# A change to a kernel

A Trainium2 kernel in raw Bass. Each change is traced through the code before it is run; then its result is given, and at the end why.

## The inputs

From the reference program:

~~~python
kernel_name = 'mk_seq_postln_d1_jaxref_r8_9eb48a'
~~~

The reference program's inputs, by name, type and shape:

~~~text
L0_attn_hidden_states: float32 [16, 256, 256]
L0_attn_qkv_w: float32 [6144, 256]
L0_attn_out_w: float32 [256, 2048]
L0_attn_gate_w: float32 [2048, 256]
L0_attn_norm_w: float32 [2048]
L0_ffn_gate_w: float32 [256, 64]
L0_ffn_bias: float32 [64]
L0_ffn_w_gate: float32 [64, 256, 96]
L0_ffn_w_up: float32 [64, 256, 96]
L0_ffn_w_down: float32 [64, 96, 256]
L0_ffn_ws_gate: float32 [256, 96]
L0_ffn_ws_up: float32 [256, 96]
L0_ffn_ws_down: float32 [96, 256]
~~~

## The kernel

This version passes the check below. Parts that the changes do not touch are left out, as marked.

~~~python
import concourse.bass as bass
from concourse import mybir
from contextlib import ExitStack
F32 = mybir.dt.float32
F16 = mybir.dt.float16
U32 = mybir.dt.uint32
ALU = mybir.AluOpType
ACT = mybir.ActivationFunctionType
P = 128
SEQS, T, HID = 16, 256, 256
TOK = SEQS * T
HEADS, HD = 32, 64
INNER = HEADS * HD
QH = 4
NQ = HEADS // QH
STEPS = SEQS * NQ
NT = T // P
NC = HID // P
QW, GW, OW = NC * 3 * 256, NC * 256, 2 * HID
PREP = QW + GW + OW
W_SCALE = 1024.0
EPS = 1e-5
EXP, TOPK, GROUPS, TOPG, FF = 64, 6, 8, 4, 96
CAP = 2 * ((2 * 128) * TOPK // EXP)
ROUTE_SCALE = 2.5
PAIRS = EXP // 2
ROW = HID + EXP
BANDS = 112
BAND = 64
NEG = -1e30
FAR = 8192.0
RING = 8
AHEAD = 6
OUTBUF = 4
PAIR_W = 2 * 2 * NC * FF + 2 * HID
FIN = 2
FINALS = TOK // P // FIN
FACT = 4
SH = 256
LN1_LINKS, ROUTE_LINKS, FIND_LINKS = 3, 14, 5
PARTS = 4
PART = NC * 256
EARLY = 3
def parts_split(quad, part):
    steps = PARTS + 1 if quad < EARLY else 2
    before = quad * (PARTS + 1) if quad < EARLY else EARLY * (PARTS + 1) + (quad - EARLY) * 2
    return before + (part + 1 if quad < EARLY else (1 if part < PARTS else steps))
def split_ranges(quad):
    return [(i * PART, (i + 1) * PART) for i in range(PARTS)] if quad < EARLY else [(0, PARTS * PART)]
def wait(eng, sem, value):
    if not (isinstance(value, int) and value <= 0):
        eng.wait_ge(sem, value)
def wait_apart(eng, passed, *waits):
    for sem, v in waits:
        wait(eng, sem, v)
    eng.sem_inc(passed, 1)
class Chain:
    def __init__(self, eng, sem, before, passed=None):
        self.eng, self.sem, self.before, self.n, self.passed = eng, sem, before, 0, passed
    def link(self, instruction):
        self.n += 1
        instruction.then_inc(self.sem, 1)
        if self.passed is None:
            self.eng.wait_ge(self.sem, self.before + self.n)
        else:
            wait_apart(self.eng, self.passed, (self.sem, self.before + self.n))
def block_kernel(nc, x, xT, wprep, normw, decay, eye, tri, w_router, bias2, w_shared, w_shared_down,
                 w_experts, w_down, slot_consts, out):
    grows = nc.dram_tensor("gather_rows", (TOK, ROW), F32, kind="Internal").ap()
    sums = nc.dram_tensor("sums", (2 * TOK + P, HID), F32, kind="Internal").ap()
    x_t = x.rearrange("(b t p) n -> b p t n", t=NT, p=P)
    xT_t = xT.rearrange("(c p) (b n) -> b p c n", p=P, b=SEQS)
    tiles = grows.rearrange("(j p) n -> j p n", p=P)[:, :, 0:HID]
    rows_t = grows.rearrange("(b t p) n -> b p t n", t=NT, p=P)
    with ExitStack() as ctx:
        def sb(name, shape, dt=F32):
            return ctx.enter_context(nc.sbuf_tensor(f"sb_{name}", shape, dt))
        def sem(name):
            return ctx.enter_context(nc.semaphore(name))
        W = sb("W", [P, 2 * NQ * (QW + GW)], F16)
# ... lines 81 to 83 left out
        D = sb("D", [P, NQ, QH * T])
        nw = sb("nw", [P, HEADS // 2])
        xs = sb("xs", [P, NC * T])
        xh = sb("xh", [P, 2 * NC * T], F16)
        xl = sb("xl", [P, 2 * NC * T], F16)
# ... lines 89 to 97 left out
        S = sb("S", [P, QH, T + P])
# ... lines 99 to 147 left out
        ids = sb("ids", [EXP, BAND])
        idsg = sb("idsg", [EXP, BAND])
        idss = sb("idss", [EXP, BAND])
        first = sb("first", [EXP, 1])
        slotc = sb("slotc", [EXP, 3 + PAIRS + BAND])
        pick, pairof, region, dummy = (slotc[:, 0:2], slotc[:, 2:2 + PAIRS], slotc[:, 2 + PAIRS:3 + PAIRS],
                                       slotc[:, 3 + PAIRS:3 + PAIRS + BAND])
        bandg = sb("bandg", [EXP, BANDS])
        bands = sb("bands", [EXP, BANDS])
        gidx = sb("gidx", [BANDS, PAIRS], U32)
        sidx = sb("sidx", [BANDS, PAIRS], U32)
        gcol = sb("gcol", [BANDS, RING], U32)
        scol = sb("scol", [BANDS, RING], U32)
        zeros = sb("zeros", [P, HID])
        flat = stage[:, :, :].rearrange("p s n -> p (s n)")
        at = [0]
        def carve(parts, bufs, n):
            at.append(at[-1] + bufs * n)
            return flat[0:parts, at[-2]:at[-1]].rearrange("p (s n) -> p s n", s=bufs)
        xg = carve(BANDS, RING, ROW)
        wo = carve(BANDS, OUTBUF, HID)
        xgT = carve(P, 2, NC * BANDS).rearrange("p s (c n) -> p s c n", c=NC)
        mhs, mh, mhT = carve(BANDS, 2, FF), carve(BANDS, 2, FF), carve(FF, 2, BANDS)
        shs = carve(FF, 2, P)
        W32 = W[:, :].bitcast(F32)
        D1 = D[:, :, :].rearrange("p q n -> p (q n)")
        shared_at = TOK // P * HID
        in_d = NQ * QH * T // PAIR_W
        ring = [D1[:, r * PAIR_W:(r + 1) * PAIR_W] for r in range(in_d)]
        ring += [W32[:, shared_at + r * PAIR_W:shared_at + (r + 1) * PAIR_W] for r in range(RING - in_d)]
        ring_gu = [s[:, 0:4 * NC * FF].rearrange("p (e c n) -> p e c n", e=2, c=NC) for s in ring]
        ring_d = [s[0:FF, 4 * NC * FF:PAIR_W].rearrange("p (e n) -> p e n", e=2) for s in ring]
        CHUNK = FIN * HID
        f0 = [D1[:, c * CHUNK:(c + 1) * CHUNK].rearrange("p (k n) -> p k n", k=FIN) for c in range(FINALS)]
        f1 = [W32[:, shared_at + c * CHUNK:shared_at + (c + 1) * CHUNK].rearrange("p (k n) -> p k n", k=FIN) for c in range(FINALS)]
        shared = W32[:, 0:shared_at].rearrange("p (t n) -> p t n", n=HID)
        fo = [shared[:, c * FIN:(c + 1) * FIN, :] for c in range(FINALS)]
        rest = W32[:, shared_at + (RING - in_d) * PAIR_W:]
        x1s = rest[:, 0:RING * HID].rearrange("p (s n) -> p s n", s=RING)
        a = RING * HID
        sxT = rest[:, a:a + 2 * NC * P].rearrange("p (s c n) -> p s c n", s=2, c=NC)
        a += 2 * NC * P
        sh = rest[0:FF, a:a + OUTBUF * P].rearrange("p (s n) -> p s n", s=OUTBUF)
        pQ, pK, pV, pG, pS0, pS1, pC, pO = [
            ctx.enter_context(nc.psum_tensor(n, [P, 512], F32))
            for n in ("pQ", "pK", "pV", "pG", "pS0", "pS1", "pC", "pO")]
        pT, pH, pHT, pDn = [pQ, pG], [pK, pS0], [pC, pO], [pV, pS1]
        s_dve_passed, s_pool_passed = sem("s_dve_passed"), sem("s_pool_passed")
        s_const = sem("s_const")
        s_init = sem("s_init")
        s_tri = sem("s_tri")
        s_nwin, s_nw = sem("s_nwin"), sem("s_nw")
        s_mhalf = sem("s_mhalf")
        s_part = [sem(f"s_part{i}") for i in range(PARTS)]
        s_stage = [sem(f"s_stage{i}") for i in range(2)]
        s_decay = [sem(f"s_decay{i}") for i in range(2)]
        s_wh, s_wl = sem("s_wh"), sem("s_wl")
        s_xin = sem("s_xin")
        s_xh = sem("s_xh")
        s_x = sem("s_x")
        s_xn = sem("s_xn")
        s_q, s_k, s_v, s_g = sem("s_q"), sem("s_k"), sem("s_v"), sem("s_g")
        s_qe, s_ke, s_ve, s_ge = sem("s_qe"), sem("s_ke"), sem("s_ve"), sem("s_ge")
        s_ql = sem("s_ql")
        s_q2 = sem("s_q2")
        s_k2 = sem("s_k2")
        s_S = sem("s_S")
        s_Sm = sem("s_Sm")
        s_C = sem("s_C")
        s_y = sem("s_y")
        s_yh, s_yl = sem("s_yh"), sem("s_yl")
        s_sq = sem("s_sq")
        s_acc = sem("s_acc")
        s_D = sem("s_D")
        s_oe = sem("s_oe")
        s_ss, s_sse = sem("s_ss"), sem("s_sse")
        s_rstd1 = sem("s_rstd1")
        s_ln1 = sem("s_ln1")
        s_z = sem("s_z")
        s_var, s_rstd2 = sem("s_var"), sem("s_rstd2")
        s_x1 = sem("s_x1")
        s_T, s_x1T = sem("s_T"), sem("s_x1T")
        s_r, s_th = sem("s_r"), sem("s_th")
        s_route = sem("s_route")
        s_mask, s_w = sem("s_mask"), sem("s_w")
        s_tile = [sem(f"s_tile{i}") for i in range(RING)]
        s_sho = sem("s_sho")
        s_cum, s_cume = sem("s_cum"), sem("s_cume")
        s_find = sem("s_find")
        s_rows = sem("s_rows")
        s_zero = sem("s_zero")
        s_ids, s_idp, s_idx = sem("s_ids"), sem("s_idp"), sem("s_idx")
        s_slots = sem("s_slots")
        s_gcol = sem("s_gcol")
        s_ring = [sem(f"s_ring{i}") for i in range(RING)]
        s_gath = [sem(f"s_gath{i}") for i in range(RING)]
        s_mT, s_xgT = sem("s_mT"), sem("s_xgT")
        s_mgu, s_mhs, s_mh = sem("s_mgu"), sem("s_mhs"), sem("s_mh")
        s_mht, s_mhT = sem("s_mht"), sem("s_mhT")
        s_md, s_wo = sem("s_md"), sem("s_wo")
        s_sc = sem("s_sc")
        s_fl = [sem(f"s_fl{i}") for i in range(FINALS)]
        s_fadd, s_fst, s_fag = sem("s_fadd"), sem("s_fst"), sem("s_fag")
        s_fv, s_frs, s_nm, s_fo, s_out = sem("s_fv"), sem("s_frs"), sem("s_nm"), sem("s_fo"), sem("s_out")
        block = ctx.enter_context(nc.Block())
        HALF = [(0, 64), (64, 128)]
        def has(g):
            return not isinstance(g, int) or 0 <= g < STEPS
        def sequences(eng, step):
            for q in range(NQ):
                step(0, q)
            with eng.Fori(1, SEQS) as b:
                for q in range(NQ):
                    step(b, q)
            for q in range(NQ):
                step(SEQS, q)
        def behind(b):
            return not (isinstance(b, int) and b == 0)
        @block.sync
        def _(sp):
            def load_weights(Q):
                if Q >= 2:
                    sp.wait_ge(s_wl, parts_split(Q - 2, PARTS))
                sp.dma_start(stage[:, Q % 2, :], wprep[Q]).then_inc(s_stage[Q % 2], 16)
            def load_decays(Q):
                sp.dma_start(D[:, Q, :], decay[Q]).then_inc(s_decay[Q % 2], 16)
            sp.dma_start(xs[:, :].rearrange("p (c n) -> p c n", c=NC), xT_t[0]).then_inc(s_xin, 16)
            for i in range(PARTS):
                sp.dma_start(stage[:, 0, i * PART:(i + 1) * PART], wprep[0][:, i * PART:(i + 1) * PART]).then_inc(s_part[i], 16)
            sp.dma_start(nw[:, :], normw).then_inc(s_nwin, 16)
            sp.dma_start(stage[:, 0, PARTS * PART:PREP], wprep[0][:, PARTS * PART:PREP]).then_inc(s_stage[0], 16)
            load_weights(1)
            load_decays(0)
            load_weights(2)
            load_decays(1)
            small = [(ident[:, :], eye), (triu32[:, :], tri), (wr[:, :, :], w_router), (b2[:, :, :], bias2),
                     (wsh[:, :, :], w_shared), (wsd[:, :], w_shared_down), (slotc[:, :], slot_consts)]
            sp.wait_ge(s_x, 1)
            sp.dma_start(xs[:, :].rearrange("p (c n) -> p c n", c=NC), xT_t[1]).then_inc(s_xin, 16)
            load_decays(2)
            for Q in range(3, NQ):
                load_weights(Q)
                load_decays(Q)
            for dst, src in small:
                sp.dma_start(dst, src).then_inc(s_const, 16)
            sp.wait_ge(s_init, 1)
            for i in range(2):
                sp.dma_start(sums[TOK * i:TOK * (i + 1), :].rearrange("(p k) n -> p (k n)", p=P).rearrange("p (r m) -> p r m", m=HID),
                             zeros[:, :].unsqueeze(1).broadcast_to([P, TOK // P, HID])).then_inc(s_zero, 16)
            sp.dma_start(sums[2 * TOK:2 * TOK + P, :], zeros[:, :]).then_inc(s_rows, 16)
            def sequence(b):
                if not (isinstance(b, int) and b == SEQS):
                    sp.wait_ge(s_x, b + 1)
                    ahead = (b + 1) % SEQS
                    sp.dma_start(xs[:, :].rearrange("p (c n) -> p c n", c=NC),
                                 xT_t[bass.ds(ahead, 1)].rearrange("o p c n -> (o p) c n")).then_inc(s_xin, 16)
                sp.wait_ge(s_z, b)
                sp.dma_start(xn[:, :, :], x_t[bass.ds(b - 1, 1)].rearrange("o p t n -> (o p) t n")).then_inc(s_xn, 16)
                sp.wait_ge(s_w, b)
                sp.dma_start(rows_t[bass.ds(b - 1, 1)].rearrange("o p t n -> (o p) t n"), xr[:, :, :]).then_inc(s_rows, 16)
            with sp.Fori(1, SEQS) as b:
                sequence(b)
            def load_pair(p, r):
                one = bass.ds(p, 1)
                sp.dma_start(ring[r][:, 0:4 * NC * FF], w_experts[one].rearrange("o p n -> (o p) n")).then_inc(s_ring[r], 16)
                sp.dma_start(ring[r][0:FF, 4 * NC * FF:PAIR_W], w_down[one].rearrange("o p n -> (o p) n")).then_inc(s_ring[r], 16)
            def load_tile(j, r):
                sp.dma_start(x1s[:, r, :], tiles[bass.ds(j, 1)].rearrange("o p n -> (o p) n")).then_inc(s_tile[r], 16)
            sp.wait_ge(s_g, STEPS)
            for r in range(in_d, RING):
                load_pair(r, r)
            sp.wait_ge(s_rows, 16 * SEQS)
            for r in range(RING):
                load_tile(r, r)
            sp.wait_ge(s_Sm, 2 * STEPS)
            for r in range(in_d):
                load_pair(r, r)
            sequence(SEQS)
            sp.wait_ge(s_rows, 16 * (SEQS + 1))
            with sp.Fori(0, PAIRS // RING - 1) as i:
                for r in range(RING):
                    before = RING * i + r
                    sp.wait_ge(s_md, before + 1)
                    load_pair(before + RING, r)
                    sp.wait_ge(s_sho, before + 1)
                    load_tile(before + RING, r)
            parts = [a.rearrange("(c k p) n -> c p k n", p=P, k=FIN) for a in (sums[0:TOK, :], sums[TOK:2 * TOK, :], out)]
            sp.wait_ge(s_sc, 16 * PAIRS)
            sp.wait_ge(s_sho, TOK // P)
            for c in range(FINALS):
                sp.dma_start(f0[c], parts[0][c]).then_inc(s_fl[c], 16)
                sp.dma_start(f1[c], parts[1][c]).then_inc(s_fl[c], 16)
            for c in range(FINALS):
                sp.wait_ge(s_fo, c + 1)
                sp.dma_start(parts[2][c], fo[c]).then_inc(s_out, 16)
            sp.wait_ge(s_out, 16 * FINALS)
        @block.tensor
        def _(pe):
            def group(dst, terms, **kw):
                for i, (a, m) in enumerate(terms):
                    last = nc.tensor.matmul(dst, a, m, start=(i == 0), stop=(i == len(terms) - 1), **kw)
                return last
            PASSES = [(0, 0), (1, 0), (0, 1)]
            def tokens(b, part, c, t0, n):
                at = (b % 2) * (NC * T) + (c * T + t0)
                return (xh, xl)[part][:, bass.ds(at, n)]
            def weights(part, q, col, n):
                return Wv[:, part, q, col:col + n]
            def transposed(b, q, bank, cols):
                for u in range(2):
                    last = group(bank[:, u * T:(u + 1) * T],
                                 [(weights(w, q, cols(c) + u * P, P), tokens(b, t, c, 0, T))
                                  for c in range(NC) for w, t in PASSES])
                return last
            def weights_split(b, q, part):
                if isinstance(b, int) and b == 0:
                    pe.wait_ge(s_wl, parts_split(q, part))
            def project_q(b, q, g):
                weights_split(b, q, 0)
                if q == 0:
                    pe.wait_ge(s_x, b + 1)
                wait(pe, s_qe, g)
                transposed(b, q, pQ, lambda c: c * 256).then_inc(s_q, 1)
            def project_k(b, q, g):
                weights_split(b, q, 1)
                wait(pe, s_ke, g)
                transposed(b, q, pK, lambda c: PART + c * 256).then_inc(s_k, 1)
            def project_v(b, q, g):
                weights_split(b, q, 2)
                wait(pe, s_ve, g)
                for t in range(NT):
                    last = group(pV[:, t * T:(t + 1) * T],
                                 [(tokens(b, tk, c, t * P, P), weights(w, q, 2 * PART + c * 256, QH * HD))
                                  for c in range(NC) for w, tk in PASSES])
                last.then_inc(s_v, 1)
            def project_gate(b, q, g):
                weights_split(b, q, 3)
                wait(pe, s_ge, g)
                transposed(b, q, pG, lambda c: 3 * PART + c * 256).then_inc(s_g, 1)
# ... lines 387 to 414 left out
            def output(b, q, h):
                pe.wait_ge(s_yl, h + 1)
                if q == 0:
                    wait(pe, s_oe, b)
                for u in range(2):
                    for t in range(NT):
                        for n, (w, y) in enumerate(PASSES):
                            last = nc.tensor.matmul(
                                pO[:, t * HID:(t + 1) * HID], (yh, yl)[y][:, u * T + t * P:u * T + (t + 1) * P],
                                Wo[:, w, q, u * HID:(u + 1) * HID], start=(q == 0 and u == 0 and t == 0 and n == 0),
                                stop=(q == NQ - 1 and u == 1 and n == 2), skip_group_check=True)
                last.then_inc(s_D, 1)
# ... lines 427 to 451 left out
            def bank_of_attention(b, q):
                done = {2: s_sse, 3: s_x1T, 4: s_th, 6: s_cume}.get(q)
                if behind(b) and done is not None:
                    pe.wait_ge(done, b)
            def step(b, q):
                g = b * NQ + q
                if isinstance(b, int) and b == 0 and q == NQ - 1:
                    pe.wait_ge(s_const, 16 * 7)
                    pe.wait_ge(s_tri, 1)
                if isinstance(b, int) and b == SEQS and q >= 2:
                    piece(b, q, STEPS)
                    return
                if has(g):
                    project_q(b, q, g)
                    project_k(b, q, g)
                if has(g - 2):
                    bank_of_attention(b, q)
                    attention((q - 2) % NQ, g - 2)
                if has(g):
                    project_v(b, q, g)
                    project_gate(b, q, g)
                if has(g - 1):
                    scores((q - 1) % NQ, g - 1, 0)
                if has(g - 2):
                    output(b, (q - 2) % NQ, g - 2)
                if has(g - 1):
                    scores((q - 1) % NQ, g - 1, 1)
                if behind(b):
# ... lines 480 to 485 left out
            def transpose_tokens(p, r):
                pe.wait_ge(s_tile[r], 16 * (p // RING + 1) if isinstance(p, int) else p * 2 + (16 - 2 * r))
                pe.wait_ge(s_gath[r], 16 * (p // RING + 1) if isinstance(p, int) else p * 2 + (16 - 2 * r))
                wait(pe, s_xgT, p - 1)
                for c in range(NC):
                    nc.tensor.transpose(pT[r % 2][:, SH + c * P:SH + (c + 1) * P], x1s[:, r, c * P:(c + 1) * P], ident[:, :])
                for c in range(NC):
                    last = nc.tensor.transpose(pT[r % 2][:, c * P:c * P + BANDS], xg[:, r, c * P:(c + 1) * P],
                                               ident[0:BANDS, 0:BANDS])
                last.then_inc(s_mT, 1)
            def gate_up(p, r):
                pe.wait_ge(s_xgT, p + 1)
                pe.wait_ge(s_ring[r], 32 * (p // RING + 1) if isinstance(p, int) else p * 4 + (32 - 4 * r))
                wait(pe, s_mh, p - 1)
                for c in range(NC):
                    for e in range(2):
                        nc.tensor.matmul(pH[r % 2][BAND * e:BAND * e + CAP, 0:2 * FF], xgT[:, r % 2, c, BAND * e:BAND * e + CAP],
                                         ring_gu[r][:, e, c, :], start=(c == 0), stop=(c == NC - 1))
                for s in range(2):
                    last = group(pH[r % 2][0:FF, SH + s * P:SH + (s + 1) * P],
                                 [(wsh[:, c, s * FF:(s + 1) * FF], sxT[:, r % 2, c, :]) for c in range(NC)])
                last.then_inc(s_mgu, 1)
            def transpose_inner(p, r):
                pe.wait_ge(s_mh, p + 1)
                wait(pe, s_mhT, p - 1)
                nc.tensor.transpose(pHT[r % 2][0:FF, 0:BANDS], mh[:, r % 2, :], ident[0:BANDS, 0:BANDS]).then_inc(s_mht, 1)
            def down(p, r):
                pe.wait_ge(s_mhT, p + 1)
                wait(pe, s_sho, p - 1)
                nc.tensor.matmul(pDn[r % 2][:, SH:SH + HID], sh[:, r % OUTBUF, :], wsd[:, :], start=True, stop=True)
                for e in range(2):
                    last = nc.tensor.matmul(pDn[r % 2][BAND * e:BAND * e + CAP, 0:HID], mhT[:, r % 2, BAND * e:BAND * e + CAP],
                                            ring_d[r][:, e, :], start=True, stop=True)
                last.then_inc(s_md, 1)
            def pairs(i):
                for r in range(RING):
                    p = RING * i + r
                    if not (isinstance(p, int) and p == PAIRS - 1):
                        transpose_tokens(p + 1, (r + 1) % RING)
                    gate_up(p, r)
                    if not (isinstance(p, int) and p < 1):
                        transpose_inner(p - 1, (r - 1) % RING)
                    if not (isinstance(p, int) and p < 2):
                        down(p - 2, (r - 2) % RING)
            pe.wait_ge(s_ke, STEPS)
# ... lines 531 to 542 left out
        def _(act):
            def split_weights(Q, parts=range(PARTS + 1)):
                i = Q % 2
                if Q > 0 and 0 in parts:
                    act.wait_ge(s_stage[i], 16 * (Q // 2 + 1))
                for n, (a, z_) in enumerate(split_ranges(Q)):
                    if n not in parts:
                        continue
                    if Q == 0:
                        act.wait_ge(s_part[n], 16)
                    nc.scalar.activation(Wv[:, 0, Q, a:z_], stage[:, i, a:z_], ACT.Copy, scale=W_SCALE).then_inc(s_wh, 1)
                if PARTS not in parts:
                    return
                if Q == 0:
                    act.wait_ge(s_stage[i], 16)
                    act.wait_ge(s_nw, 1)
                for u in range(2):
                    a = QW + GW + u * HID
                    last = nc.scalar.activation(Wo[:, 0, Q, u * HID:(u + 1) * HID], stage[:, i, a:a + HID],
                                                ACT.Copy, scale=nw[:, 2 * Q + u:2 * Q + u + 1])
                last.then_inc(s_wh, 1)
            def act_q(q, g):
                act.wait_ge(s_q, g + 1)
                wait(act, s_q2, g)
                wait(act, s_S, 2 * (g - 1))
                nc.scalar.activation(q32[:, :, :], pQ[:, :].rearrange("p (u n) -> p u n", u=2), ACT.Silu, scale=1 / W_SCALE)
                for e, (a, z_) in enumerate(HALF):
                    src = pQ[a:z_, :].rearrange("p (u n) -> p u n", u=2)
                    for lo, hi in HALF:
                        last = nc.scalar.activation(q2h[q % 2][lo:hi, :, e, :], src, ACT.Silu, scale=1 / W_SCALE)
                last.then_inc(s_qe, 1)
            def act_k(q, g):
                act.wait_ge(s_k, g + 1)
                wait(act, s_k2, g)
                a, b_ = [pK[lo:hi, :].rearrange("p (u n) -> p u n", u=2) for lo, hi in HALF]
                nc.scalar.activation(k32[:, :, :], pK[:, :].rearrange("p (u n) -> p u n", u=2), ACT.Silu, scale=1 / W_SCALE)
                nc.scalar.activation(k2[q % 2][0:64, :, 0, :], a, ACT.Silu, scale=1 / W_SCALE)
                nc.scalar.activation(k2[q % 2][0:64, :, 1, :], b_, ACT.Silu, scale=1 / W_SCALE)
                nc.scalar.activation(khB[64:128, :, :], b_, ACT.Silu, scale=1 / W_SCALE).then_inc(s_ke, 1)
            def act_v(q, g):
                act.wait_ge(s_v, g + 1)
                wait(act, s_C, g - 1)
                nc.scalar.activation(v32[q % 2][:, :, :].rearrange("p t n -> p (t n)"), pV[:, :], ACT.Silu,
                                     scale=1 / W_SCALE).then_inc(s_ve, 1)
            def act_gate(q, g):
                act.wait_ge(s_g, g + 1)
                wait(act, s_y, g - 1)
                nc.scalar.activation(gt[q % 2][:, :], pG[:, :], ACT.Tanh, scale=0.5 / W_SCALE).then_inc(s_ge, 1)
            def act_y(h):
                act.wait_ge(s_y, h + 1)
                wait(act, s_D, h)
                nc.scalar.activation(yh[:, :], y32[:, :], ACT.Copy).then_inc(s_yh, 1)
                wait(act, s_acc, h)
                nc.scalar.activation(sq[:, :], pC[:, :], ACT.Square).then_inc(s_sq, 1)
            def piece(b, q):
                if q == 3:
                    act.wait_ge(s_T, b)
                    nc.scalar.activation(x1T[:, :, :].rearrange("p c n -> p (c n)"), pC[:, :], ACT.Copy).then_inc(s_x1T, 1)
                if q == 4:
                    act.wait_ge(s_r, b)
                    nc.scalar.activation(th[:, :, :].rearrange("p t n -> p (t n)"), pC[:, 0:NT * EXP], ACT.Tanh,
                                         scale=0.5).then_inc(s_th, 1)
            def step(b, q):
                g = b * NQ + q
                if behind(b):
                    piece(b, q)
                early = isinstance(b, int) and b == 0 and q + 1 < EARLY
                if isinstance(b, int) and b == 0 and EARLY <= q + 1 < NQ:
                    split_weights(q + 1)
                if has(g):
                    act_q(q, g)
                if early:
                    split_weights(q + 1, (0, 1))
                if has(g - 2):
                    act_y(g - 2)
                if has(g):
                    act_k(q, g)
                    if early:
                        split_weights(q + 1, (2,))
                    act_v(q, g)
                    if early:
                        split_weights(q + 1, (3, PARTS))
                    act_gate(q, g)
            act.wait_ge(s_xin, 16)
            nc.scalar.activation(xh[:, 0:NC * T], xs[:, :], ACT.Copy).then_inc(s_xh, 1)
            split_weights(0)
            sequences(act, step)
            def evacuate(p, r):
                act.wait_ge(s_mT, p + 1)
                wait(act, s_mgu, p - 1)
                bank = pT[r % 2][:, :].rearrange("p (s c n) -> p s c n", s=2, c=NC)
                nc.scalar.activation(xgT[:, r % 2, :, :], bank[:, 0, :, 0:BANDS], ACT.Copy)
                nc.scalar.activation(sxT[:, r % 2, :, :], bank[:, 1, :, :], ACT.Copy).then_inc(s_xgT, 1)
            def pairs(i):
                for r in range(RING):
                    p = RING * i + r
                    if not (isinstance(p, int) and p == PAIRS - 1):
                        evacuate(p + 1, (r + 1) % RING)
                    act.wait_ge(s_mgu, p + 1)
                    wait(act, s_mh, p - 1)
                    nc.scalar.activation(mhs[:, r % 2, :], pH[r % 2][0:BANDS, 0:FF], ACT.Silu)
                    nc.scalar.activation(shs[:, r % 2, :], pH[r % 2][0:FF, SH:SH + P], ACT.Silu).then_inc(s_mhs, 1)
                    if not (isinstance(p, int) and p < 1):
                        evacuate_inner(p - 1, (r - 1) % RING)
            def evacuate_inner(p, r):
                act.wait_ge(s_mht, p + 1)
                wait(act, s_md, p - 1)
                nc.scalar.activation(mhT[:, r % 2, :], pHT[r % 2][0:FF, 0:BANDS], ACT.Copy).then_inc(s_mhT, 1)
            evacuate(0, 0)
            pairs(0)
            with act.Fori(1, PAIRS // RING - 1) as i:
                pairs(i)
            pairs(PAIRS // RING - 1)
            evacuate_inner(PAIRS - 1, RING - 1)
            for c in range(FINALS):
                act.wait_ge(s_nm, c + 1)
                for k in range(FIN):
                    last = nc.scalar.activation(fo[c][:, k, :], f0[c][:, k, :], ACT.Identity,
                                                scale=frs[:, c % FACT, k:k + 1], bias=nmr[:, c % FACT, k:k + 1])
                last.then_inc(s_fo, 1)
        @block.vector
        def _(dve):
            def split_weights(Q, parts=range(PARTS + 1)):
                i = Q % 2
                for n, (a, z_) in enumerate(split_ranges(Q)):
                    if n not in parts:
                        continue
                    dve.wait_ge(s_wh, parts_split(Q, n))
                    nc.vector.scalar_tensor_tensor(Wv[:, 1, Q, a:z_], stage[:, i, a:z_], W_SCALE, Wv[:, 0, Q, a:z_],
                                                   ALU.mult, ALU.subtract).then_inc(s_wl, 1)
                if PARTS not in parts:
                    return
                dve.wait_ge(s_wh, parts_split(Q, PARTS))
                for u in range(2):
                    a = QW + GW + u * HID
                    cols = slice(u * HID, (u + 1) * HID)
                    last = nc.vector.scalar_tensor_tensor(Wo[:, 1, Q, cols], stage[:, i, a:a + HID],
                                                          nw[:, 2 * Q + u:2 * Q + u + 1], Wo[:, 0, Q, cols],
                                                          ALU.mult, ALU.subtract)
                last.then_inc(s_wl, 1)
            def gate(q, h):
                dve.wait_ge(s_C, h + 1)
                dve.wait_ge(s_ge, h + 1)
                nc.vector.scalar_tensor_tensor(y32[:, :], gt[q % 2][:, :], 1.0, pC[:, :], ALU.add, ALU.mult).then_inc(s_y, 1)
            def low_y(h):
                dve.wait_ge(s_yh, h + 1)
                nc.vector.tensor_tensor(yl[:, :], y32[:, :], yh[:, :], ALU.subtract).then_inc(s_yl, 1)
            def low_q(q, g):
                dve.wait_ge(s_qe, g + 1)
                h, l = q2h[q % 2], q2l[q % 2]
                nc.vector.tensor_tensor(l[0:64, :, 0, :], q32[0:64, :, :], h[0:64, :, 0, :], ALU.subtract)
                nc.vector.tensor_tensor(l[64:128, :, 1, :], q32[64:128, :, :], h[64:128, :, 1, :], ALU.subtract).then_inc(s_ql, 1)
                dve.wait_ge(s_ql, g + 1)
                nc.vector.tensor_copy(l[64:128, :, 0, :], l[0:64, :, 0, :])
                nc.vector.tensor_copy(l[0:64, :, 1, :], l[64:128, :, 1, :]).then_inc(s_q2, 1)
            def low_k(q, g):
                dve.wait_ge(s_ke, g + 1)
                k = k2[q % 2]
                nc.vector.tensor_tensor(k[64:128, :, 0, :], k32[0:64, :, :], k[0:64, :, 0, :], ALU.subtract)
                nc.vector.tensor_tensor(k[64:128, :, 1, :], k32[64:128, :, :], khB[64:128, :, :], ALU.subtract).then_inc(s_k2, 1)
            def decayed(b, q, h, u):
                dve.wait_ge(s_S, 2 * h + u + 1)
                if isinstance(b, int) and u == 0 and b == 0:
                    dve.wait_ge(s_decay[q % 2], 16 * (q // 2 + 1))
                d = D[:, q, :].rearrange("p (h n) -> p h n", h=QH)[:, 2 * u:2 * u + 2, :]
                nc.vector.tensor_tensor(S[:, 2 * u:2 * u + 2, 0:T], pS0[:, :].rearrange("p (h n) -> p h n", h=2), d, ALU.mult)
                nc.vector.tensor_tensor(S[:, 2 * u:2 * u + 2, T:T + P], pS1[:, 0:2 * P].rearrange("p (h n) -> p h n", h=2),
                                        d[:, :, 0:P], ALU.mult).then_inc(s_Sm, 1)
            def norm_sums(b):
                f = (2 * W_SCALE) ** 2
                dve.wait_ge(s_ss, b)
                nc.vector.tensor_scalar(ssv[:, :], pC[:, 0:NT], f / INNER, f * EPS, ALU.mult, ALU.add).then_inc(s_sse, 1)
            def residual(b):
                chain = Chain(dve, s_ln1, LN1_LINKS * (b - 1), s_dve_passed)
                dve.wait_ge(s_oe, b)
                dve.wait_ge(s_rstd1, b)
                dve.wait_ge(s_xn, 16 * b)
                for t in range(NT):
                    last = nc.vector.scalar_tensor_tensor(z[:, t, :], o32[:, t, :], rstd1[:, t:t + 1], xn[:, t, :], ALU.mult, ALU.add)
                last.then_inc(s_z, 1)
                dve.wait_ge(s_z, b + 1)
                for t in range(NT):
                    last = nc.vector.bn_stats(st6[:, 0, t, :], z[:, t, :])
                chain.link(last)
                for t in range(NT):
                    last = nc.vector.bn_aggr(mv[:, t, :], st6[:, 0, t, :])
                chain.link(last)
                last = nc.vector.tensor_scalar(vv[:, 0:NT], mv[:, 0:NT, 1], EPS, None, ALU.add)
                chain.link(last)
                nc.vector.tensor_copy(ssv[:, :], vv[:, 0:NT]).then_inc(s_var, 1)
                assert chain.n == LN1_LINKS
            def normed(b):
                dve.wait_ge(s_rstd2, b)
                dve.wait_ge(s_rows, 16 * b)
                for t in range(NT):
                    last = nc.vector.tensor_scalar(xr[:, t, 0:HID], z[:, t, :], mv[:, t, 0:1], rstd2[:, t:t + 1],
                                                   ALU.subtract, ALU.mult)
                last.then_inc(s_x1, 1)
            route = {}
            def route_scores(b):
                chain = route["chain"] = Chain(dve, s_route, ROUTE_LINKS * (b - 1), s_dve_passed)
                dve.wait_ge(s_th, b)
                chain.link(nc.vector.tensor_scalar(sc[:, :, :], th[:, :, :], 0.5, 0.5, ALU.mult, ALU.add))
                chain.link(nc.vector.tensor_tensor(scb[:, :, :], sc[:, :, :], b2[:, :, :], ALU.add))
                by_group = scb[:, :, :].rearrange("p t (g e) -> p (t g) e", g=GROUPS)
                for k in range(NT * GROUPS):
                    last = nc.vector.max(top[:, k, :], by_group[:, k, :])
                chain.link(last)
            def route_groups(b):
                chain = route["chain"]
                best = top[:, :, :].rearrange("p (t g) e -> p t g e", t=NT)
                chain.link(nc.vector.tensor_tensor(gs[:, :, 0:GROUPS], best[:, :, :, 0], best[:, :, :, 1], ALU.add))
                for t in range(NT):
                    last = nc.vector.max(g8[:, t, :], gs[:, t, :])
                chain.link(last)
                chain.link(nc.vector.memset(g8[:, :, TOPG:8], NEG))
                for t in range(NT):
                    last = nc.vector.match_replace(grep[:, t, :], g8[:, t, :], gs[:, t, :], NEG)
                chain.link(last)
                chain.link(nc.vector.tensor_tensor(uns[:, :, :], grep[:, :, 0:GROUPS], gs[:, :, 0:GROUPS], ALU.is_equal))
# ... lines 763 to 780 left out
                                                          accum_out=wsum[:, t:t + 1])
                chain.link(last)
                chain.link(nc.vector.reciprocal(wrec[:, :], wsum[:, :]))
                for t in range(NT):
                    last = nc.vector.tensor_scalar(xr[:, t, HID:ROW], wsel[:, t, :], wrec[:, t:t + 1], ROUTE_SCALE,
                                                   ALU.mult, ALU.mult)
                last.then_inc(s_w, 1)
                assert chain.n == ROUTE_LINKS, chain.n
            def evacuate_output(b):
                dve.wait_ge(s_D, 8 * b)
                nc.vector.tensor_copy(o32[:, :, :].rearrange("p t n -> p (t n)"), pO[:, :]).then_inc(s_oe, 1)
            def running_counts(b):
                dve.wait_ge(s_cum, b)
                nc.vector.tensor_scalar(cumb[:, 0:T], pC[0:EXP, 0:T], carry[:, 0:1], None, ALU.add).then_inc(s_cume, 1)
            def search(b):
                wait_apart(dve, s_dve_passed, (s_cume, b))
                for k in range(0, CAP, 8):
                    nc.vector.max_index(found[:, k:k + 8], vals[:, k:k + 8], cumb[:, :])
            def fill_slots(b):
                chain = Chain(dve, s_find, FIND_LINKS * (b - 1), s_dve_passed)
                chain.link(nc.vector.tensor_copy(carry[:, :], cumb[:, T - 1:T]))
                chain.link(nc.vector.tensor_copy(foundf[:, :], found[:, :]))
                chain.link(nc.vector.tensor_scalar(pen[:, :], foundf[:, :], float(T), FAR, ALU.is_ge, ALU.mult))
                chain.link(nc.vector.scalar_tensor_tensor(cand[:, :], foundf[:, :], first[:, 0:1], pen[:, :], ALU.add, ALU.add))
                nc.vector.tensor_tensor(ids[:, 0:CAP], ids[:, 0:CAP], cand[:, :], ALU.min)
                chain.link(nc.vector.tensor_scalar(first[:, :], first[:, :], float(T), None, ALU.add))
                assert chain.n == FIND_LINKS, chain.n
            def step(b, q):
                g = b * NQ + q
                if isinstance(b, int) and b == 0 and q == NQ - 1:
                    dve.wait_ge(s_const, 16 * 7)
                    nc.vector.tensor_copy(triu[:, :], triu32[:, :]).then_inc(s_tri, 1)
                    dve.wait_ge(s_mhalf, 2)
                    nc.vector.tensor_copy(cumb[:, T:T + CAP], vals[:, :])
                if behind(b):
                    if q == 2:
                        norm_sums(b)
                        evacuate_output(b)
                        residual(b)
                    if q == 4:
                        route_scores(b)
                    if q == 5:
                        route_groups(b)
                        route_experts(b)
                    if q == 6:
                        running_counts(b)
                        search(b)
                    if q == 7:
                        fill_slots(b)
                        route_weights(b)
                early = isinstance(b, int) and b == 0 and q + 1 < EARLY
                if isinstance(b, int) and b == 0 and EARLY <= q + 1 < NQ:
                    split_weights(q + 1)
                if has(g - 2):
                    gate((q - 2) % NQ, g - 2)
                if has(g):
                    low_q(q, g)
                if early:
                    split_weights(q + 1, (0, 1))
                if has(g - 2):
                    low_y(g - 2)
                if behind(b) and q == 2:
                    normed(b)
                if has(g - 1):
                    decayed(b, (q - 1) % NQ, g - 1, 0)
                if early:
                    split_weights(q + 1, (2,))
                if has(g):
                    low_k(q, g)
                if has(g - 1):
                    decayed(b, (q - 1) % NQ, g - 1, 1)
                if early:
                    split_weights(q + 1, (3, PARTS))
                if isinstance(b, int) and b == 0 and q == NQ - 1:
                    dve.wait_ge(s_decay[q % 2], 16 * (q // 2 + 1))
                if isinstance(b, int) and b == SEQS and q == 1:
                    nc.vector.memset(wo, 0.0)
            nc.vector.memset(zeros[:, :], 0.0).then_inc(s_init, 1)
            nc.vector.memset(z[:, :, :], 0.0).then_inc(s_z, 1)
            for a, value in ((ones[:, :], 1.0), (gs[:, :, :], NEG), (carry[:, :], 0.0), (first[:, :], 0.0),
                             (ids[:, :], 4 * FAR)):
                nc.vector.memset(a, value)
            dve.wait_ge(s_xh, 1)
            nc.vector.tensor_tensor(xl[:, 0:NC * T], xs[:, :], xh[:, 0:NC * T], ALU.subtract).then_inc(s_x, 1)
            dve.wait_ge(s_nwin, 16)
            nc.vector.tensor_scalar(nw[:, :], nw[:, :], W_SCALE, None, ALU.mult).then_inc(s_nw, 1)
            split_weights(0)
            sequences(dve, step)
            chain = Chain(dve, s_slots, 0)
            nc.vector.scalar_tensor_tensor(idss[:, :], ids[:, :], region, dummy, ALU.add, ALU.min)
            chain.link(nc.vector.tensor_scalar(idsg[:, :], ids[:, :], float(TOK - 1), None, ALU.min))
            for dst, src in ((bandg, idsg), (bands, idss)):
                for e, (a, z_) in enumerate(((0, BAND), (BAND, BANDS))):
                    last = nc.vector.tensor_scalar(dst[:, a:z_], src[:, 0:z_ - a], pick[:, e:e + 1], None, ALU.mult)
            last.then_inc(s_ids, 1)
            dve.wait_ge(s_idp, 1)
            nc.vector.tensor_copy(gidx[:, :], pC[0:BANDS, 0:PAIRS])
            nc.vector.tensor_copy(sidx[:, :], pO[0:BANDS, 0:PAIRS]).then_inc(s_idx, 1)
            dve.wait_ge(s_idx, 1)
            def gather_column(p, r):
                nc.vector.tensor_copy(gcol[:, r:r + 1], gidx[:, bass.ds(p, 1)]).then_inc(s_gcol, 1)
            def weigh(p, r):
                dve.wait_ge(s_md, p + 1)
                wait(dve, s_sc, 16 * (p + 1 - OUTBUF))
                for e in range(2):
                    a = BAND * e
                    last = nc.vector.tensor_scalar(wo[a:a + CAP, r % OUTBUF, :], pDn[r % 2][a:a + CAP, 0:HID],
                                                   xg[a:a + CAP, r, bass.ds(2 * p + (HID + e), 1)], None, ALU.mult)
                last.then_inc(s_wo, 1)
                nc.vector.tensor_tensor(shared[:, bass.ds(p, 1), :].rearrange("p o n -> p (o n)"), pDn[r % 2][:, SH:SH + HID],
                                        x1s[:, r, :], ALU.add).then_inc(s_sho, 1)
            def pairs(i):
                for r in range(RING):
                    p = RING * i + r
                    dve.wait_ge(s_mhs, p + 1)
                    wait(dve, s_mht, p - 1)
                    wait(dve, s_md, p + 1 - OUTBUF)
                    nc.vector.tensor_tensor(sh[:, r % OUTBUF, :], shs[:, r % 2, :], pH[r % 2][0:FF, SH + P:SH + 2 * P], ALU.mult)
                    nc.vector.tensor_tensor(mh[:, r % 2, :], mhs[:, r % 2, :], pH[r % 2][0:BANDS, FF:2 * FF],
                                            ALU.mult).then_inc(s_mh, 1)
                    nc.vector.tensor_copy(scol[:, r:r + 1], sidx[:, bass.ds(p, 1)])
                    if not (isinstance(p, int) and p < 2):
                        weigh(p - 2, (r - 2) % RING)
                    if not (isinstance(p, int) and p + AHEAD >= PAIRS):
                        gather_column(p + AHEAD, (r + AHEAD) % RING)
            for p in range(AHEAD):
                gather_column(p, p)
            pairs(0)
            with dve.Fori(1, PAIRS // RING - 1) as i:
                pairs(i)
# ... lines 911 to 944 left out
        def _(pool):
            def split_tokens(b):
                at = (b % 2) * (NC * T)
                waits = [(s_xin, 16 * (b + 1))]
                if not (isinstance(b, int) and b < 2):
                    waits.append((s_g, NQ * (b - 1)))
                wait_apart(pool, s_pool_passed, *waits)
                nc.gpsimd.tensor_copy(xh[:, bass.ds(at, NC * T)], xs[:, :]).then_inc(s_xh, 1)
                pool.wait_ge(s_xh, b + 1)
                nc.gpsimd.tensor_tensor(xl[:, bass.ds(at, NC * T)], xs[:, :], xh[:, bass.ds(at, NC * T)], ALU.subtract).then_inc(s_x, 1)
            def add_squares(b, q, h):
                if q == 0:
                    wait_apart(pool, s_pool_passed, (s_sq, h + 1), (s_ss, b))
                    nc.gpsimd.tensor_copy(acc[:, :], sq[:, :]).then_inc(s_acc, 1)
                else:
                    pool.wait_ge(s_sq, h + 1)
                    pool.wait_ge(s_acc, h)
                    nc.gpsimd.tensor_tensor(acc[:, :], acc[:, :], sq[:, :], ALU.add).then_inc(s_acc, 1)
            def step(b, q):
                g = b * NQ + q
                last_b = isinstance(b, int) and b == SEQS
                if behind(b) and q == 2:
                    pool.wait_ge(s_sse, b)
                    nc.gpsimd.tensor_tensor(rstd1[:, :], ssv[:, :], mhalf[:, 0:NT], ALU.pow).then_inc(s_rstd1, 1)
                    pool.wait_ge(s_var, b)
                    nc.gpsimd.tensor_tensor(rstd2[:, 0:NT], vv[:, 0:NT], mhalf[:, 0:NT], ALU.pow).then_inc(s_rstd2, 1)
                if has(g - 2):
                    add_squares(b, (q - 2) % NQ, g - 2)
                if q == 3 and not last_b:
                    split_tokens(b + 1)
            nc.gpsimd.memset(mhalf[:, :], -0.5).then_inc(s_mhalf, 1)
            nc.gpsimd.iota(vals[:, :], [[1, CAP]], base=1, channel_multiplier=0, allow_small_or_imprecise_dtypes=True).then_inc(s_mhalf, 1)
            sequences(pool, step)
            def gather(p, r):
                wait_apart(pool, s_pool_passed, (s_gcol, p + 1), (s_wo, p + 1 - RING))
                nc.gpsimd.indirect_dma_start(xg[:, r, :], None, grows[:, :],
                                             bass.IndirectOffsetOnAxis(ap=gcol[:, r:r + 1], axis=0)).then_inc(s_gath[r], 16)
            def pairs(i):
                for r in range(RING):
                    p = RING * i + r
                    if not (isinstance(p, int) and p + AHEAD >= PAIRS):
                        gather(p + AHEAD, (r + AHEAD) % RING)
                    wait_apart(pool, s_pool_passed, (s_wo, p + 1), (s_sc, 16 * p))
                    nc.gpsimd.indirect_dma_start(sums[:, :], bass.IndirectOffsetOnAxis(ap=scol[:, r:r + 1], axis=0),
                                                 wo[:, r % OUTBUF, :], None, compute_op=ALU.add).then_inc(s_sc, 16)
            pool.wait_ge(s_rows, 16 * (SEQS + 1))
            for p in range(AHEAD):
                gather(p, p)
# ... lines 993 to 1000 left out
def kernel(**inputs):
# ... lines 1002 to 1011 left out
    dist = np.arange(T)[None, :] - np.arange(P)[:, None]
    decay = np.where(dist >= 0, np.exp(-slope.astype(np.float64)[:, None, None] * np.maximum(dist, 0)), 0.0).astype(np.float32)
    decay = decay.reshape(NQ, QH, P, T).transpose(0, 2, 1, 3).reshape(NQ, P, QH * T)
    tri = np.concatenate([np.triu(np.ones((P, P), np.float32)), np.ones((P, T - P), np.float32)], axis=1)
    e = np.arange(EXP)
# ... lines 1017 to 1021 left out
    arrays = {
# ... lines 1023 to 1025 left out
        "normw": a["L0_attn_norm_w"].reshape(HEADS // 2, P).T,
        "decay": decay,
        "eye": np.eye(P, dtype=np.float32),
        "tri": tri,
# ... lines 1030 to 1039 left out
    aps = {k: nc.dram_tensor(k, v.shape, mybir.dt.from_np(v.dtype), kind="ExternalInput").ap() for k, v in arrays.items()}
    out = nc.dram_tensor("out", (TOK, HID), F32, kind="ExternalOutput").ap()
    block_kernel(nc, **aps, out=out)
    r = run_bass_kernel_spmd(nc, [arrays], core_ids=[0])
    return r.results[0]["out"].reshape(SEQS, T, HID)
~~~

## The check

Each version is built for the chip and then run in the instruction-level simulator with its race detector on. The run must end, and the outputs must be finite and agree with the reference within bounds. A version can fail by a data race, a semaphore race, a deadlock, NaN or inf, wrong values, a read of memory that it has not written, or a refusal by the build. The simulator fills memory that was never written with NaN and refuses most reads of bytes that still belong to an earlier tile.

## Change 1, to the kernel above

~~~diff
--- before.py
+++ after.py
@@ -295,18 +295,20 @@
                 sp.dma_start(sums[TOK * i:TOK * (i + 1), :].rearrange("(p k) n -> p (k n)", p=P).rearrange("p (r m) -> p r m", m=HID),
                              zeros[:, :].unsqueeze(1).broadcast_to([P, TOK // P, HID])).then_inc(s_zero, 16)
             sp.dma_start(sums[2 * TOK:2 * TOK + P, :], zeros[:, :]).then_inc(s_rows, 16)
-            def sequence(b):
-                if not (isinstance(b, int) and b == SEQS):
-                    sp.wait_ge(s_x, b + 1)
-                    ahead = (b + 1) % SEQS
-                    sp.dma_start(xs[:, :].rearrange("p (c n) -> p c n", c=NC),
-                                 xT_t[bass.ds(ahead, 1)].rearrange("o p c n -> (o p) c n")).then_inc(s_xin, 16)
+            def load_tokens(b):
                 sp.wait_ge(s_z, b)
                 sp.dma_start(xn[:, :, :], x_t[bass.ds(b - 1, 1)].rearrange("o p t n -> (o p) t n")).then_inc(s_xn, 16)
+            def store_rows(b):
                 sp.wait_ge(s_w, b)
                 sp.dma_start(rows_t[bass.ds(b - 1, 1)].rearrange("o p t n -> (o p) t n"), xr[:, :, :]).then_inc(s_rows, 16)
             with sp.Fori(1, SEQS) as b:
-                sequence(b)
+                sp.wait_ge(s_x, b + 1)
+                ahead = (b + 1) % SEQS
+                sp.dma_start(xs[:, :].rearrange("p (c n) -> p c n", c=NC),
+                             xT_t[bass.ds(ahead, 1)].rearrange("o p c n -> (o p) c n")).then_inc(s_xin, 16)
+                load_tokens(b)
+                store_rows(b)
+            load_tokens(SEQS)
             def load_pair(p, r):
                 one = bass.ds(p, 1)
                 sp.dma_start(ring[r][:, 0:4 * NC * FF], w_experts[one].rearrange("o p n -> (o p) n")).then_inc(s_ring[r], 16)
@@ -322,7 +324,7 @@
             sp.wait_ge(s_Sm, 2 * STEPS)
             for r in range(in_d):
                 load_pair(r, r)
-            sequence(SEQS)
+            store_rows(SEQS)
             sp.wait_ge(s_rows, 16 * (SEQS + 1))
             with sp.Fori(0, PAIRS // RING - 1) as i:
                 for r in range(RING):
@@ -833,6 +835,8 @@
                     split_weights(q + 1)
                 if has(g - 2):
                     gate((q - 2) % NQ, g - 2)
+                if has(g - 1) and early:
+                    decayed(b, (q - 1) % NQ, g - 1, 0)
                 if has(g):
                     low_q(q, g)
                 if early:
@@ -841,7 +845,7 @@
                     low_y(g - 2)
                 if behind(b) and q == 2:
                     normed(b)
-                if has(g - 1):
+                if has(g - 1) and not early:
                     decayed(b, (q - 1) % NQ, g - 1, 0)
                 if early:
                     split_weights(q + 1, (2,))
~~~

### Trace

1. The diff, hunk by hunk.
 - Hunk 1 (sync queue): `sequence(b)` is divided into `load_tokens(b)` (wait `s_z`, DMA into `xn`, `s_xn` +16) and `store_rows(b)` (wait `s_w`, DMA from `xr`, `s_rows` +16). The `xs` prefetch goes inline in the `Fori`. `load_tokens(SEQS)` is issued straight after the loop.
 - Hunk 2 (sync queue): `store_rows(SEQS)` stands where `sequence(SEQS)` stood.
 - Hunk 3 (vector queue): `decayed(b, q-1, g-1, 0)` is called ahead of `low_q` if `early`. It touches `S`, `pS0`, `pS1`, `D`, `s_S`, `s_decay`, `s_Sm`.
 - Hunk 4: the old call is kept under `not early`.

2. Does the loop still issue the same DMAs for b = 1..15? At b = 1: wait `s_x` >= 2, load `xT_t[2]`, wait `s_z` >= 1, load `x_t[0]`, wait `s_w` >= 1, store rows 0. At b = 15: wait `s_x` >= 16, `ahead` = 16 % 16 = 0, load `xT_t[0]`, wait `s_z` >= 15, load `x_t[14]`, wait `s_w` >= 15, store rows 14. The old guard `b == SEQS` was false for every loop trip, so the trips are identical instruction by instruction.

3. May `xn` be overwritten at the new place? `load_tokens(16)` waits `s_z` >= 16. The opening `memset(z...)` gives 1, and each `residual(b)` adds one through `last.then_inc(s_z, 1)`, so 16 is reached when `residual(15)` completes. That increment sits on the second of the two `scalar_tensor_tensor` reads of `xn`, and the first precedes it on the vector queue, which the Trainium skill's PSUM page gives as strict FIFO. The previous `xn` DMA (15) has landed as well, because `residual(15)` waited `s_xn` >= 240. So the write is ordered after both the old write and the old reads.

4. Does the reader of the new data still wait for it? `residual(16)` has `dve.wait_ge(s_xn, 16 * b)`, that is 256, which needs all sixteen loads in full. No other `xn` DMA is in flight beside the sixteenth, so partial increments cannot mix. The declaration of `xn` is in a left-out line; no printed carving of `stage`, `D` or `W` yields it.

5. Can the new wait on the sync queue block something upstream? `s_z` = 16 comes from vector step (15, 2). That step needs `xn` load 15, `s_rstd1` and `s_oe`, all fed by work issued earlier. Sync has just passed `s_w` >= 15, and `route_weights(15)` lies in vector step (15, 7), behind `residual(15)`. So the wait is already satisfied when sync arrives, and no cycle starts here.

6. What of the waits that used to stand before that load? It formerly followed `s_g` >= 128, `s_rows` >= 256 and `s_Sm` >= 256. None of these guards `xn`; the guard is `s_z`, which is retained. The pair and tile loads still follow their own waits. `store_rows(16)` still waits `s_w` >= 16, and the counter goes from 16 * 16 (the dummy rows plus 15 stores) to 16 * 17, as the next line waits. `normed(16)` waits `s_rows` >= 256 before it rewrites `xr`, reached without that last store.

7. For which steps does hunk 3 act? `early` means b == 0 and q + 1 < 3, so q is 0 or 1. At q = 0, `has(-1)` is false. At q = 1 the call is `decayed(0, 0, 0, 0)`: exactly one call moves, its waits with it, past `low_q(1)` and `split_weights(2, (0, 1))`. `early` is assigned just above its first use, and with a symbolic b it is False. The two guards are complementary, so `s_Sm` keeps its count.

8. Could waiting for `s_S` >= 1 before `low_q(1)` deadlock? The producer is PE step (0, 1): `project_q`, `project_k`, `project_v`, `project_gate` for g = 1, then `scores(0, 0, 0)`.
 - The projections need `s_wl` >= 6, 7, 8, 9. `parts_split(1, 0)` = 5 + 1 = 6. The splits of Q = 1 are all issued in vector step (0, 0) as (0, 1), (2,), (3, 4), giving counts 6 to 10.
 - They need `s_qe`, `s_ke`, `s_ve`, `s_ge` >= 1, all from scalar step (0, 0). Those scalar calls wait `s_q2` >= 0, `s_k2` >= 0, `s_C` >= -1 and `s_y` >= -1, which hold from the start.
 - `split_weights(1)` on scalar needs `s_stage[1]` >= 16, a load without prior wait.
 None of these names `low_q(1)` or the split of Q = 2.

9. What does `scores(0, 0, 0)` itself wait on? Its body is left out. The operands of head group 0 come from `low_q(0)`, `low_k(0)` and scalar step 0, all ahead of the new call. In the original order it had to finish before `low_k(1)`. The only new exclusions are `low_q(1)` and parts 0 and 1 of Q = 2, which serve group 1 and PE step (0, 2); no printed line ties group 0 to them.

10. Does delaying `low_q(1)` strand another engine? It raises `s_q2` to 2, awaited by `act_q(2)` in scalar step (0, 2). Scalar step (0, 1) has `act_q(1)` waiting `s_q2` >= 1, already met by step 0, and then its own splits of Q = 2, which wait `s_stage[0]` >= 32. That load waits only `s_wl` >= 5. PE reaches `scores(0, 0, 0)` regardless, so vector continues.

11. Is `D[:, 0]` present? `decayed` keeps `dve.wait_ge(s_decay[0], 16)`. One concern is `load_decays(2)`, which increments the same semaphore and may be in flight, and the skill's DMA page warns that two DMAs sharing a semaphore can fill a count early. Sync issues `load_decays(2)` after `s_wl` >= 5 and `s_x` >= 1, both reached well before either placement of the wait. In the old order `split_weights(2, ...)` implied only that the stage load had landed; that semaphore does not cover the `D` transfer. So the move neither adds the exposure nor takes away a semaphore that closed it. It remains a small doubt.

12. Is `S` or a PSUM bank touched in conflict? This is the first write of `S[:, 0:2]`, before any `attention`, which starts at g = 2. `pS0` and `pS1` are read after `s_S` >= 1. The `s_Sm` increment now comes earlier, so anything relying on it to imply `low_q(1)` would suffer; `low_k(1)` still comes after `low_q(1)`, and the projections wait on `s_wl` by name. `low_q`, the split and `decayed` share no bytes, and the operands are unchanged in kind.

13. Weighing: the riskiest new access is the advanced `xn` DMA, closed by `sp.wait_ge(s_z, b)` with b = 16. The moved `decayed` waits on work that precedes it on every engine. The residual risks are the unseen `scores` waits and the shared `s_decay[0]`. The forecast is a pass.

Verdict before the run: it passes the check (chance of passing: 92 in 100).

### Result

The version failed with a semaphore race.

~~~text
SemaphoreRace: DVE (I-3730) waits for semaphore $114 s_decay0 >= 16, which can be met by SP (I-60) (incremented it to 16) and also by SP (I-66) (incremented it to 32): on hardware the wait may pass after either.
~~~

## Trying a fix

Step 11 raised this exposure but dismissed it. `load_decays(0)` (I-60) and `load_decays(2)` (I-66) both add 16 to `s_decay0`. Sync waits for `s_wl` >= 5 and `s_x` >= 1 between them, never for the first decay load to land, so engine increments of the second can help meet the vector wait for 16. The second load is ordered neither after that wait nor after the increments it counts. The early `decayed` call in hunk 3 set this off: it lifts the wait above `split_weights(2, (0, 1))`, which follows `s_stage[0]` >= 32. A repair must order each reused decay semaphore's next load after the previous one. Waiting inside `load_decays` does so for every Q from 2 to 7 and keeps the early call.

~~~diff
--- before.py
+++ after.py
@@ -271,4 +271,6 @@
                 sp.dma_start(stage[:, Q % 2, :], wprep[Q]).then_inc(s_stage[Q % 2], 16)
             def load_decays(Q):
+                if Q >= 2:
+                    sp.wait_ge(s_decay[Q % 2], 16 * (Q // 2))
                 sp.dma_start(D[:, Q, :], decay[Q]).then_inc(s_decay[Q % 2], 16)
             sp.dma_start(xs[:, :].rearrange("p (c n) -> p c n", c=NC), xT_t[0]).then_inc(s_xin, 16)
~~~

Each load now starts after its semaphore's earlier loads have landed: Q = 2 and 3 wait for 16, 4 and 5 for 32, 6 and 7 for 48. The awaited loads are already issued and depend on no later work, so no deadlock arises, and the final counts stay at 64. The vector wait for 16 can be met only by load 0. What remains is a second fault behind this one, in the left-out `scores` or the advanced `xn` load; that seems unlikely. Chance of passing: 91 in 100.

The patched version passed the check.

The run confirms that ordering the decay loads clears the report with the early `decayed` call kept; nothing was run on a chip. It is a cure, but "A repair must order each reused decay semaphore's next load" goes too far: one semaphore per quad would serve too. Sync gives up the overlap of its later loads with the awaited decay load. The waits for Q = 3 to 7 were not tested alone.

## Why change 1 failed

The rule is the message's, and the Trainium skill's DMA page agrees: two DMAs in flight on one semaphore can fill a count early. A chip could read unlanded parts of `D[:, 0]` (not run). Before the change the split held the wait back until `load_weights(2)`, issued after `load_decays(0)`, had landed. By the same page each engine's increment lands after its earlier writes.

The trace in hindsight. Step 11 went wrong. It raised the right pair and the right warning, then closed with "that semaphore does not cover the `D` transfer. So the move neither adds the exposure nor takes away a semaphore that closed it." The stage semaphore does cover it. Both destinations, `D[:, 0, :]` and `stage[:, 0, :]`, span 128 partitions, so both loads likely use all 16 engines, and a full `s_stage[0]` = 32 then implies that the first decay load has landed.

Step 7 named the split that the call passes, and step 11 followed its wait back as far as the stage load, but no step went on to the sync queue for what is issued ahead of that load. Step 13 then carried the shared `s_decay[0]` only as a residual risk. The conclusions about `xn` (steps 3 and 4) and about deadlock (step 8) agree with the printed lines, and the patched version passed with both moves in place.

To carry over. When a wait on a semaphore shared by several DMAs moves ahead of other work, follow the waits in that work back to the DMA queue: they may be what proved that the first DMA had landed before a later one could fill the count.
